# A change to a kernel

A Trainium2 kernel in raw Bass. Each change is traced through the code before it is run; then its result is given, and at the end why.

## The inputs

From the reference program:

~~~python
kernel_name = 'mk_conv_attn_hybrid_d2_conv_nchw384_r4_d7ed9b'
~~~

The reference program's inputs, by name, type and shape:

~~~text
x: float32 [16, 96, 16, 16]
L0_conv_w_i2s: float32 [192, 96, 1, 3]
L0_conv_w_s2s: float32 [192, 48, 1, 3]
L0_conv_w_skip: float32 [96, 48, 1, 1]
L0_conv_b_skip: float32 [96]
L1_attn_Wq: float32 [6, 96, 16]
L1_attn_Wk: float32 [6, 96, 16]
L1_attn_Wv: float32 [6, 96, 16]
L1_attn_Wp: float32 [96, 96]
L1_attn_bp: float32 [96]
L1_ffn_gate_w: float32 [96, 4]
L1_ffn_gate_b: float32 [4]
L1_ffn_w1: float32 [4, 96, 384]
L1_ffn_b1: float32 [4, 384]
L1_ffn_w2: float32 [4, 384, 96]
L1_ffn_b2: float32 [4, 96]
~~~

## The kernel

This version passes the check below. Parts that the changes do not touch are left out, as marked.

~~~python
from contextlib import ExitStack
import concourse.bass as bass
from concourse import mybir
F32 = mybir.dt.float32
F32R = mybir.dt.float32r
BF16 = mybir.dt.bfloat16
ALU = mybir.AluOpType
ACT = mybir.ActivationFunctionType
AX = mybir.AxisListType
B, C, ROWS, W = 16, 96, 16, 16
FEAT = 48
PADW = W + 1
HPADW = W + 2
GATE_M = 64 + FEAT
HALF = B // 2
HC = HALF * W
HEADS, HS = 6, 16
VW = 32
VB = 3 * VW + HS
TT = 128
SPB = 4
BT = SPB * TT
NBLK = B * ROWS * W // BT
STEPS = 2 * ROWS
E, HID = 4, 384
NCH = E * HID // 128
CPE = HID // 128
SCALE = float(C) ** -0.5
GATE_STEPS = 14
HG = (3, 2)
UNITS = [(a, t, h) for a in range(2) for t in range(2) for h in range(0, HEADS, HG[t])]
NU = len(UNITS)
TILE_END = [1 + max(u for u, (a, t, _) in enumerate(UNITS) if 2 * a + t == s) for s in range(SPB)]
FILL = [16, 3, 3, 2, 3, 3, 2, 2, 2, 0]
TAIL = SPB * NCH - sum(FILL)
TAIL_EARLY = min(TAIL, 9)
PT_ON_ACT = (1, 2, 4, 6, 8, 9)
EARLY_T0, EARLY_XT = 1, 4
def hybrid_kernel(nc, x, w_input, w_state, b_skip, wq, wk, wv, wp, bp,
                  gate_w, gate_b, w1, b1, w2, b2, ident, ident_bf, causal_bf, lower, out):
    with ExitStack() as ctx:
        def sb(name, shape, dt=F32):
            return ctx.enter_context(nc.sbuf_tensor(name, shape, dt))
        def bank(name):
            return ctx.enter_context(nc.psum_tensor(name, [128, 512], F32))
        def sem(name):
            return ctx.enter_context(nc.semaphore(name))
# ... lines 48 to 61 left out
        whi = sb("whi", [C, 2 * C + 128], F32R)
        wlo = sb("wlo", [C, 2 * C + 128], F32R)
# ... lines 64 to 97 left out
        x1hi = sb("x1hi", [C, BT], F32R)
        x1lo = sb("x1lo", [C, BT], F32R)
        x1f = sb("x1f", [C, BT])
        q_cur = sb("q_cur", [C, 2, BT], F32R)
        q_st = sb("q_st", [C, 2, BT], F32R)
        k_cur = sb("k_cur", [C, 2, BT], F32R)
        k_bd = sb("k_bd", [C, 2, 2, 2, 3, 2 * TT], F32R)
# ... lines 105 to 139 left out
        M = bank("M")
        A = bank("A")
        S = [bank("S0"), bank("S1")]
        T = bank("T")
        F = [bank("F0"), bank("F1"), bank("F2")]
        G = F + [A]
        L1 = [F[0], A, F[1], F[2]]
        L2 = [F[0], F[2], F[1], F[2]]
        K = [M, T]
        def last_chunk(bank):
            return max(c for c in range(NCH) if L1[c % 4] is bank)
# ... lines 151 to 154 left out
        q_ready = sem("q_ready")
        k_ready = sem("k_ready")
# ... lines 157 to 168 left out
        t0_done = sem("t0_done")
        x1hi_done = sem("x1hi_done")
        qhi_done = sem("qhi_done")
        khi_done = sem("khi_done")
        v_done = sem("v_done")
        exp_done = sem("exp_done")
# ... lines 175 to 183 left out
        ln1_aggr = sem("ln1_aggr")
        xh_done = sem("xh_done")
        x1lo_done = sem("x1lo_done")
        qlo_done = sem("qlo_done")
        klo_done = sem("klo_done")
        max_done = sem("max_done")
        rden_done = sem("rden_done")
# ... lines 191 to 193 left out
        ln2_aggr = sem("ln2_aggr")
        xh2_done = sem("xh2_done")
        x2lo_done = sem("x2lo_done")
        route_dve = sem("route_dve")
        comb = sem("comb")
        scaled = sem("scaled")
        rs1_step = sem("rs1_step")
        rs2_step = sem("rs2_step")
        tb_done = sem("tb_done")
        x1f_done = sem("x1f_done")
        t1p_done = sem("t1p_done")
        w_input_in = sem("w_input_in")
        w_rec_in = sem("w_rec_in")
        x_in = [sem(f"x_in{i}") for i in range(4)]
        w_in = sem("w_in")
        w1_in = sem("w1_in")
        t_staged = sem("t_staged")
        q_in = [sem("q_in0"), sem("q_in1")]
        q_in_first = [sem("q_in_first0"), sem("q_in_first1")]
        kbd_in = [[sem(f"kbd_in{a}{g}") for g in range(2)] for a in range(2)]
        y_out = sem("y_out")
        zeroed = sem("zeroed")
        w_dve = sem("w_dve")
        w_act = sem("w_act")
        W_REC, W_QK, W_ALL = 4, 5, 10
        N_WIN = 14
        block = ctx.enter_context(nc.Block())
        def x_row(r0):
            return x_pad[:, bass.ds(r0 * (B * PADW), B * PADW)].rearrange("p (b w) -> p b w", w=PADW)
        KBD = 6 * 16
        TRI = 3 * HS
        def out_parts(slot):
            return [divmod(i, NCH) for i in range(sum(FILL[:slot]), sum(FILL[:slot + 1]))]
        def wait_alone(eng, semaphore, value):
            if not isinstance(value, int):
                value = eng.snap(eng.to_reg(value))
            eng.wait_ge(zeroed, 5)
            eng.wait_ge(semaphore, value)
        def as_f32(ap):
            return ap.bitcast(F32)
        def queries_taken(eng, n, g):
            if isinstance(n, int) and n == 0:
                eng.wait_ge(q_in_first[g], 32)
            else:
                eng.wait_ge(q_in[g], 32 * n)
        def load_queries(eng, g, taken):
            for part in range(2):
                eng.dma_start(as_f32(q_st[part * TRI:(part + 1) * TRI, g, :]),
                              as_f32(q_cur[g * TRI:(g + 1) * TRI, part, :])).then_inc(taken[g], 16)
        @block.sync
        def _(sp):
            row = B * PADW
            sp.dma_start(win_sb[:], w_input).then_inc(w_input_in, 16)
            for i, (r0, r1) in enumerate(((0, 2), (2, 4), (4, 10), (10, ROWS))):
                sp.dma_start(x_pad[:, r0 * row:r1 * row], x[:, r0 * row:r1 * row]).then_inc(x_in[i], 16)
                if i == 0:
                    sp.dma_start(wst_sb[:], w_state).then_inc(w_rec_in, 16)
                if i == 1:
                    sp.dma_start(bsk_sb[:], b_skip).then_inc(w_rec_in, 16)
                if i == 3:
                    for dst, src in ((id_sb[:], ident), (idb_sb[:], ident_bf), (causal_sb[:], causal_bf),
                                     (lower_sb[:], lower), (wraw[:, 0:C], wq), (wraw[:, C:2 * C], wk),
                                     (wraw[:, 2 * C:], gate_w), (wv_sb[:], wv), (wp_sb[:], wp), (bp_sb[:], bp),
                                     (gb_sb[:], gate_b), (b1_sb[:], b1), (b2_sb[:], b2), (w2_sb[:], w2)):
                        sp.dma_start(dst, src).then_inc(w_in, 16)
                    sp.dma_start(w1raw, w1).then_inc(w1_in, 16)
            def stage(n):
                sp.dma_start(t_st[:], t_cm[:, bass.ds(n * BT, BT)]).then_inc(t_staged, 16)
            def load_keys(a, g):
                cols = slice(a * 2 * TT, (a + 1) * 2 * TT)
                for i in range(3):
                    h = 3 * g + i
                    rows_h = slice(h * HS, (h + 1) * HS)
                    upper, lower_ = slice(i * HS, (i + 1) * HS), slice(TRI + i * HS, TRI + (i + 1) * HS)
                    sp.dma_start(as_f32(k_bd[upper, a, :, g, i, :]), as_f32(k_cur[rows_h, :, cols])
                                 ).then_inc(kbd_in[a][g], 16)
                    sp.dma_start(as_f32(k_bd[lower_, a, 0, g, i, :]), as_f32(k_cur[rows_h, 0, cols])
                                 ).then_inc(kbd_in[a][g], 16)
            def store_y(n):
                wait_alone(sp, comb, 16 * n + 16)
                sp.dma_start(out[bass.ds(n, 1)].rearrange("a p s c -> p (a s) c"), y_sb[:]).then_inc(y_out, 16)
            def body(n, first=False, store=True, more=True):
                if first:
                    sp.wait_ge(klo_done, 1)
                    load_keys(0, 0)
                    load_keys(0, 1)
                else:
                    wait_alone(sp, scores_ready, NU * n)
                    wait_alone(sp, qlo_done, n + 1)
                    load_queries(sp, 0, q_in)
                    load_queries(sp, 1, q_in)
                    wait_alone(sp, klo_done, n + 1)
                    load_keys(0, 0)
                    load_keys(0, 1)
                if store:
                    store_y(n - 2)
                load_keys(1, 0)
                load_keys(1, 1)
                if more:
                    wait_alone(sp, tt_ready, n + 2)
                    stage(n + 2)
            sp.wait_ge(zeroed, 5)
            sp.wait_ge(t_half, STEPS)
            stage(1)
            body(0, first=True, store=False)
            body(1, store=False)
            with sp.Fori(2, NBLK - 2) as n:
                body(n)
            for n in range(NBLK - 2, NBLK):
                body(n, more=False)
            store_y(NBLK - 2)
            for s0, s1 in ((0, SPB - 1), (SPB - 1, SPB)):
                sp.wait_ge(comb, 16 * (NBLK - 1) + 4 * s1)
                sp.dma_start(out[NBLK - 1, :, s0:s1], y_sb[:, s0:s1]).then_inc(y_out, 16)
            sp.wait_ge(y_out, 16 * (NBLK + 1))
        @block.gpsimd
        def _(pool):
            nc.gpsimd.memset(h_pad[:], 0.0).then_inc(zeroed, 1)
            nc.gpsimd.memset(c2[:], 0.0).then_inc(zeroed, 1)
            nc.gpsimd.memset(as_f32(k_bd[:]), 0.0).then_inc(zeroed, 1)
            nc.gpsimd.memset(v_cur[:], 0.0).then_inc(zeroed, 1)
            nc.gpsimd.memset(nhalf[:], -0.5).then_inc(zeroed, 1)
            pool.wait_ge(zeroed, 5)
            def rstd1(n):
                wait_alone(pool, ln1_aggr, 4 * n + 4)
                nc.gpsimd.tensor_scalar(ve1[:], mv1[:, :, 1], 1e-5, None, ALU.add).then_inc(rs1_step, 1)
                pool.wait_ge(rs1_step, 2 * n + 1)
                nc.gpsimd.tensor_tensor(rs1[:], ve1[:], nhalf[:], ALU.pow).then_inc(rs1_step, 1)
            def rstd2(n, s):
                wait_alone(pool, ln2_aggr, 4 * n + s + 1)
                nc.gpsimd.tensor_scalar(ve2[:, s:s + 1], mv2[:, s, 1:2], 1e-5, None, ALU.add).then_inc(rs2_step, 1)
                pool.wait_ge(rs2_step, 8 * n + 2 * s + 1)
                nc.gpsimd.tensor_tensor(rs2[:, s:s + 1], ve2[:, s:s + 1], nhalf[:, 0:1], ALU.pow).then_inc(rs2_step, 1)
            def residual(n):
                pool.wait_ge(t0_done, n + 1)
                nc.gpsimd.tensor_tensor(tb[:], t0[:], bp_sb[:].unsqueeze(1).to_broadcast((128, SPB, C)),
                                        ALU.add).then_inc(tb_done, 1)
            def scale(n, u):
                wait_alone(pool, rden_done, NU * n + u + 1)
                _, t, _ = UNITS[u]
                nk = TT * (t + 1)
                for i in range(HG[t]):
                    p = p_sb[:, u % 3, i * nk:(i + 1) * nk]
                    last = nc.gpsimd.tensor_scalar(p, p, rden[:, u % 3, i:i + 1], 1.0, ALU.mult, ALU.mult)
                last.then_inc(scaled, 1)
            def x1_whole(n):
                wait_alone(pool, x1lo_done, n + 1)
                nc.gpsimd.tensor_tensor(x1f[:], as_f32(x1hi[:]), as_f32(x1lo[:]), ALU.add).then_inc(x1f_done, 1)
            def keep_t1(n, first):
                wait_alone(pool, t1_done, 4 * n + 4)
                if not first:
                    wait_alone(pool, comb, 16 * n)
                nc.gpsimd.tensor_copy(t1p[:], t1[:]).then_inc(t1p_done, 1)
            def body(n, first=False, last=False):
                scale(n, 0)
                for j in range(NU):
                    if j + 1 < NU:
                        scale(n, j + 1)
                    if j == EARLY_T0 + 1 and not last:
                        rstd1(n + 1)
                    for s in range(SPB - 1):
                        if j == TILE_END[s] + 1:
                            rstd2(n, s)
                rstd2(n, SPB - 1)
                keep_t1(n, first)
                if not last:
                    residual(n + 1)
                    x1_whole(n + 1)
            pool.wait_ge(w_in, 16 * N_WIN)
            rstd1(0)
            residual(0)
            x1_whole(0)
            pool.wait_ge(qlo_done, 1)
            load_queries(nc.gpsimd, 0, q_in_first)
            load_queries(nc.gpsimd, 1, q_in_first)
            body(0, first=True)
            with pool.Fori(1, NBLK - 1) as n:
                body(n)
            body(NBLK - 1, last=True)
        def take_pt(eng, n, u, first=False):
            t = UNITS[u][1]
            w = HG[t] * (t + 1) * TT
            eng.wait_ge(pt_ready, NU * n + u + 1)
            if u >= 2 or not first:
                eng.wait_ge(av_ready, NU * n + u - 1)
            copy = nc.scalar.copy if u in PT_ON_ACT else nc.vector.tensor_copy
            copy(pt_sb[:, u % 2, 0:w], T[:, 0:w]).then_inc(pt_done, 1)
        @block.scalar
        def _(act):
            def cell_gates(m, hb, src):
                act.wait_ge(gates_ready, m + 1)
                v = src[:, 0:2 * HC].rearrange("p (c n) -> p c n", c=2)
                nc.scalar.activation(t_fg[:, hb], v[64:64 + FEAT], ACT.Tanh, scale=0.5).then_inc(gates_tanh, 1)
                nc.scalar.activation(t_ig[:, hb], v[0:FEAT], ACT.Tanh, scale=0.5).then_inc(gates_tanh, 1)
            def cell_out(m, hb):
                act.wait_ge(cell_dve, 5 * m + 4)
                nc.scalar.activation(tc_sb[:, hb], c4[:, hb], ACT.Tanh, scale=0.25).then_inc(cell_tanh, 1)
            def rec0(it):
                for q in range(4):
                    m = 4 * it + q
                    cell_gates(m, q % 2, G[q])
                    cell_out(m, q % 2)
            rec0(0)
            with act.Fori(1, ROWS // 2) as it:
                rec0(it)
            act.wait_ge(w_in, 16 * N_WIN)
            nc.scalar.copy(whi[:], wraw[:]).then_inc(w_act, 1)
            def take_t0(n, first=False):
                act.wait_ge(tt_ready, n + 1)
                if not first:
                    act.wait_ge(tb_done, n)
                nc.scalar.copy(t0[:], M[:, 0:SPB * C].rearrange("p (s c) -> p s c", s=SPB)).then_inc(t0_done, 1)
            def take_x1(n):
                act.wait_ge(xt_ready, n + 1)
                nc.scalar.copy(x1hi[:], M[0:C, :]).then_inc(x1hi_done, 1)
            def take_q(n):
                act.wait_ge(q_ready, n + 1)
                nc.scalar.mul(q_cur[:, 0, :], S[0][0:C, :], SCALE).then_inc(qhi_done, 1)
            def take_k(n):
                act.wait_ge(k_ready, n + 1)
                nc.scalar.copy(k_cur[:, 0, :], S[1][0:C, :]).then_inc(khi_done, 1)
            def take_v(n):
                act.wait_ge(v_ready, n + 1)
                nc.scalar.copy(v_cur[:, :, :, 0:3 * VW].rearrange("p s b (u w) -> p s b u w", w=VW)[..., 0:HS],
                               M[:, 0:SPB * C].rearrange("p (s b u d) -> p s b u d", s=SPB, b=2, u=3)
                               ).then_inc(v_done, 1)
            def exps(n, u, first=False):
                act.wait_ge(max_done, NU * n + u + 1)
                if u >= 3 or not first:
                    act.wait_ge(pt_ready, NU * n + u - 2)
                _, t, _ = UNITS[u]
                nk = TT * (t + 1)
                for i in range(HG[t]):
                    last = nc.scalar.activation(p_sb[:, u % 3, i * nk:(i + 1) * nk], S[u % 2][:, i * nk:(i + 1) * nk],
                                                ACT.Exp, bias=nmax[:, u % 3, i:i + 1],
                                                accum_out=den[:, u % 3, i:i + 1])
                last.then_inc(exp_done, 1)
            def heads_out(n, s, first=False):
                act.wait_ge(av_ready, NU * n + TILE_END[s])
                if s or not first:
                    act.wait_ge(proj_ready, 4 * n + s)
                nc.scalar.copy(o_t[:], A[0:C, 0:TT]).then_inc(ot_done, 1)
            def body(n, first=False, last=False):
                if not first:
                    act.wait_ge(route_dve, GATE_STEPS * (n - 1) + 3)
                    nc.scalar.activation(ge[:], gd[:], ACT.Exp).then_inc(route_exp, 1)
                exps(n, 0, first)
                take_v(n)
                exps(n, 1, first)
                for j in range(NU):
                    for s in range(SPB - 1):
                        if j == TILE_END[s]:
                            heads_out(n, s, first)
                    if j in PT_ON_ACT:
                        take_pt(act, n, j, first)
                    if j + 2 < NU:
                        exps(n, j + 2, first)
                    if j == EARLY_T0 and not last:
                        take_t0(n + 1)
                    if j == EARLY_XT and not last:
                        take_x1(n + 1)
                heads_out(n, SPB - 1, first)
                if not last:
                    for per_sample in kbd_in:
                        for taken in per_sample:
                            act.wait_ge(taken, KBD * (n + 1))
                    for g in range(2):
                        queries_taken(act, n, g)
                    take_q(n + 1)
                    take_k(n + 1)
                act.wait_ge(x2t_ready, n + 1)
                nc.scalar.copy(x2hi[:], T[0:C, :]).then_inc(x2hi_done, 1)
                if not first:
                    act.wait_ge(y_ready, 4 * n)
                for c in range(NCH):
                    act.wait_ge(hid_ready, NCH * n + c + 1)
                    nc.scalar.activation(hid[:, c, :], L1[c % 4][:], ACT.Gelu, bias=b1_sb[:, c:c + 1]
                                         ).then_inc(gelu_done, 1)
                    if c == 3:
                        act.wait_ge(route_ready, n + 1)
                        nc.scalar.copy(gt_sb[:], M[0:E, :]).then_inc(route_copied, 1)
            take_t0(0, first=True)
            take_x1(0)
            take_k(0)
            take_q(0)
            nc.scalar.copy(b2t[:], b2_sb[:]).then_inc(w_act, 1)
            act.wait_ge(w1_in, 16)
            nc.scalar.copy(w1hi[:], w1raw).then_inc(w_act, 1)
            body(0, first=True)
            with act.Fori(1, NBLK - 1) as n:
                body(n)
            body(NBLK - 1, last=True)
            act.wait_ge(route_dve, GATE_STEPS * (NBLK - 1) + 3)
            nc.scalar.activation(ge[:], gd[:], ACT.Exp).then_inc(route_exp, 1)
        @block.vector
        def _(dve):
            V = nc.vector
            steps = [0]
            def setup_step(ins):
                steps[0] += 1
                ins.then_inc(w_dve, 1)
            dve.wait_ge(w_input_in, 16)
            setup_step(V.tensor_tensor(wi_sb[:, 1], wi_sb[:, 1], wim_sb[:], ALU.mult))
            dve.wait_ge(w_rec_in, 16 * 2)
            setup_step(V.tensor_scalar(wsa_sb[:], wsa_sb[:], 0.5, None, ALU.mult))
            setup_step(V.tensor_scalar(wsb_sb[:], wsb_sb[:], 0.5, None, ALU.mult))
            setup_step(V.scalar_tensor_tensor(wsk_sb[:], wsk_sb[:], 0.5, wskm_sb[:], ALU.mult, ALU.mult))
            dve.wait_ge(zeroed, 2)
            def split_qk_weights():
                dve.wait_ge(w_act, 1)
                setup_step(V.tensor_tensor(wlo[:], wraw[:], as_f32(whi[:]), ALU.subtract))
            def split_expert_weights():
                setup_step(V.memset(as_f32(ones2[:]), 1.0))
                dve.wait_ge(w_act, 2)
                setup_step(V.tensor_tensor(b2l[:], b2_sb[:], as_f32(b2t[:]), ALU.subtract))
                setup_step(V.tensor_scalar(b2p[:], as_f32(b2t[:]), id_sb[0:2, 0:1], None, ALU.mult))
                dve.wait_ge(w_act, 3)
                setup_step(V.tensor_tensor(w1lo[:], w1raw, as_f32(w1hi[:]), ALU.subtract))
                dve.wait_ge(w_dve, W_ALL - 1)
                setup_step(V.scalar_tensor_tensor(b2hl[:], b2l[:], id_sb[0:2, 1:2], b2p[:], ALU.mult, ALU.add))
                assert steps[0] == W_ALL
            def cell(m, hb):
                dve.wait_ge(gates_tanh, 2 * m + 1)
                V.tensor_scalar(g1[:, hb], t_fg[:, hb, 1], 1.0, None, ALU.add).then_inc(cell_dve, 1)
                V.scalar_tensor_tensor(fc[:, hb], t_fg[:, hb, 0], 1.0, c2[:, hb], ALU.add, ALU.mult).then_inc(cell_dve, 1)
                dve.wait_ge(gates_tanh, 2 * m + 2)
                dve.wait_ge(cell_dve, 5 * m + 1)
                V.scalar_tensor_tensor(ig[:, hb], t_ig[:, hb, 1], 1.0, g1[:, hb], ALU.add, ALU.mult).then_inc(cell_dve, 1)
                dve.wait_ge(cell_dve, 5 * m + 3)
                V.tensor_tensor(c4[:, hb], fc[:, hb], ig[:, hb], ALU.add).then_inc(cell_dve, 1)
                dve.wait_ge(cell_dve, 5 * m + 4)
                V.tensor_scalar(c2[:, hb], c4[:, hb], 0.5, None, ALU.mult).then_inc(cell_dve, 1)
            def cell_h(m, hb, first=False):
                dve.wait_ge(cell_tanh, m + 1)
                if not first:
                    dve.wait_ge(skip_ready, m - 1)
                o = t_ig[:, hb, 0].rearrange("p (b w) -> p b w", w=W)
                t = tc_sb[:, hb].rearrange("p (b w) -> p b w", w=W)
                bs = slice(hb * HALF, (hb + 1) * HALF)
                V.scalar_tensor_tensor(h_pad[0:FEAT, bs, 1:1 + W], o, 1.0, t, ALU.add, ALU.mult).then_inc(h_ready, 1)
                V.scalar_tensor_tensor(h_pad[64:64 + FEAT, bs, 0:W], o, 1.0, t, ALU.add, ALU.mult).then_inc(h_ready, 1)
            def add_skip(m, hb, row):
                dve.wait_ge(skip_ready, m + 1)
                bs = slice(hb * HALF, (hb + 1) * HALF)
                dst = t_cm[:].rearrange("p (b t) -> p b t", t=ROWS * W)[:, bs, bass.ds(row * W, W)]
                V.scalar_tensor_tensor(dst, K[hb][0:C, 0:HC].rearrange("p (b w) -> p b w", w=W),
                                       bsk_sb[:, 0:1], x_row(row)[:, bs, 1:], ALU.add, ALU.add).then_inc(t_half, 1)
            def rec0(it, first):
                for q in range(4):
                    m, hb = 4 * it + q, q % 2
                    cell(m, hb)
                    cell_h(m, hb, first=first and q < 2)
                    if q >= 2 or not first:
                        add_skip(m - 2, hb, 2 * it + q // 2 - 1)
# ... lines 548 to 556 left out
            def norm1(n):
                dve.wait_ge(t0_done, n + 1)
                for s in range(SPB):
                    V.bn_stats(st1[:, s], t0[:, s]).then_inc(ln1_stats, 1)
                wait_alone(dve, ln1_stats, 4 * n + 4)
                for s in range(SPB):
                    V.bn_aggr(mv1[:, s], st1[:, s]).then_inc(ln1_aggr, 1)
            def normalize1(n):
                dve.wait_ge(rs1_step, 2 * n + 2)
                for s in range(SPB):
                    V.tensor_scalar(xh[:, s], t0[:, s], mv1[:, s, 0:1], rs1[:, s:s + 1],
                                    ALU.subtract, ALU.mult).then_inc(xh_done, 1)
            def x1_rest(n):
                dve.wait_ge(x1hi_done, n + 1)
                V.tensor_tensor(x1lo[:], M[0:C, :], as_f32(x1hi[:]), ALU.subtract).then_inc(x1lo_done, 1)
            def q_rest(n):
                dve.wait_ge(qhi_done, n + 1)
                V.scalar_tensor_tensor(q_cur[:, 1, :], S[0][0:C, :], SCALE, as_f32(q_cur[:, 0, :]), ALU.mult, ALU.subtract
                                       ).then_inc(qlo_done, 1)
            def k_rest(n):
                dve.wait_ge(khi_done, n + 1)
                V.tensor_tensor(k_cur[:, 1, :], S[1][0:C, :], as_f32(k_cur[:, 0, :]), ALU.subtract
                                ).then_inc(klo_done, 1)
            def row_max(n, u):
                _, t, _ = UNITS[u]
                nk = TT * (t + 1)
                dve.wait_ge(scores_ready, NU * n + u + 1)
                V.tensor_reduce(nmax[:, u % 3, 0:HG[t]], S[u % 2][:, 0:HG[t] * nk].rearrange("p (h k) -> p h k", k=nk),
                                AX.X, ALU.max, negate=True).then_inc(max_done, 1)
            def recip(n, u):
                dve.wait_ge(exp_done, NU * n + u + 1)
                hg = HG[UNITS[u][1]]
                V.reciprocal(rden[:, u % 3, 0:hg], den[:, u % 3, 0:hg]).then_inc(rden_done, 1)
            def attn_residual(n, s, first=False):
                dve.wait_ge(proj_ready, 4 * n + s + 1)
                dve.wait_ge(tb_done, n + 1)
                if s == 0 and not first:
                    dve.wait_ge(t1p_done, n)
                V.tensor_tensor(t1[:, s], M[:, 0:C], tb[:, s], ALU.add).then_inc(t1_done, 1)
                dve.wait_ge(t1_done, 4 * n + s + 1)
                V.bn_stats(st2[:, s], t1[:, s]).then_inc(ln2_stats, 1)
                wait_alone(dve, ln2_stats, 4 * n + s + 1)
                V.bn_aggr(mv2[:, s], st2[:, s]).then_inc(ln2_aggr, 1)
            def normalize2(n, s):
                dve.wait_ge(rs2_step, 8 * n + 2 * s + 2)
                V.tensor_scalar(xh2[:, s], t1[:, s], mv2[:, s, 0:1], rs2[:, s:s + 1],
                                ALU.subtract, ALU.mult).then_inc(xh2_done, 1)
            def route(n, part):
                base = GATE_STEPS * n
                ej = (128, SPB, E, E)
# ... lines 607 to 643 left out
            def combine(n, s, first):
                dve.wait_ge(y_ready, 4 * n + s + 1)
                dve.wait_ge(t1p_done, n + 1)
                if s == 0 and not first:
                    dve.wait_ge(y_out, 16 * n)
                for e in range(E):
                    if e:
                        dve.wait_ge(comb, 16 * n + 4 * s + e)
                    V.scalar_tensor_tensor(y_sb[:, s], L2[s][:, e * C:(e + 1) * C], gw[:, s, e:e + 1],
                                           t1p[:, s] if e == 0 else y_sb[:, s], ALU.mult, ALU.add).then_inc(comb, 1)
            def body(n, first=False, second=False, last=False):
                if not first:
                    route(n - 1, 1)
                recip(n, 0)
                if first:
                    row_max(0, 1)
                else:
                    route(n - 1, 2)
                for j in range(NU):
                    if j + 2 < NU:
                        row_max(n, j + 2)
                    if j + 1 < NU:
                        recip(n, j + 1)
                    if j not in PT_ON_ACT:
                        take_pt(dve, n, j, first)
                    if j == EARLY_XT + 1 and not last:
                        x1_rest(n + 1)
                    if not first and j:
                        for s, c in out_parts(j - 1):
                            if c == NCH - 1:
                                combine(n - 1, s, second)
                    if not last:
                        if j == EARLY_T0 + 1:
                            norm1(n + 1)
                        if j == EARLY_T0 + 2:
                            normalize1(n + 1)
                    for s in range(SPB - 1):
                        if j == TILE_END[s] + 1:
                            attn_residual(n, s, first)
                        if j == TILE_END[s] + 2:
                            normalize2(n, s)
                attn_residual(n, SPB - 1)
                if not last:
                    q_rest(n + 1)
                normalize2(n, SPB - 1)
                if not last:
                    k_rest(n + 1)
                dve.wait_ge(x2hi_done, n + 1)
                V.tensor_tensor(x2lo[:], T[0:C, :], as_f32(x2hi[:]), ALU.subtract).then_inc(x2lo_done, 1)
                if not first:
                    for s in range(sum(FILL[:-1]) // NCH, SPB):
                        combine(n - 1, s, second)
                route(n, 0)
                if not last:
                    row_max(n + 1, 0)
                    row_max(n + 1, 1)
# ... lines 700 to 716 left out
        def _(pe):
            mm = nc.tensor.matmul
            def split3(dst, hi_l, lo_l, hi_r, lo_r, stop=True, **kw):
                mm(dst, hi_l, hi_r, start=True, stop=False, **kw)
                mm(dst, hi_l, lo_r, start=False, stop=False, **kw)
                return mm(dst, lo_l, hi_r, start=False, stop=stop, **kw)
            def input_part(m, q, row, ready=False, fresh=False):
                bs = slice(q % 2 * HALF, (q % 2 + 1) * HALF)
                if not fresh:
                    pe.wait_ge(gates_tanh, 2 * m - 6)
                xr = x_row(row)
                for c in range(2):
                    for tap in range(2):
                        last = mm(G[q][0:GATE_M, c * HC:(c + 1) * HC], wi_sb[:, tap, c], xr[:, bs, tap:tap + W],
                                  start=(c == 0 and tap == 0), stop=ready, skip_group_check=True)
                if ready:
                    last.then_inc(gates_ready, 1)
            def state_part(m, q):
                bs = slice(q % 2 * HALF, (q % 2 + 1) * HALF)
                pe.wait_ge(h_ready, 2 * m - 2)
                for c in range(2):
                    d = G[q][0:GATE_M, c * HC:(c + 1) * HC]
                    mm(d, wsa_sb[:, c], h_pad[:, bs, 0:W], start=False, stop=False, skip_group_check=True)
                    last = mm(d, wsb_sb[:, c], h_pad[:, bs, 2:2 + W], start=False, stop=True, skip_group_check=True)
                last.then_inc(gates_ready, 1)
            def skip(m, hb, fresh=False):
                bs = slice(hb * HALF, (hb + 1) * HALF)
                if not fresh:
                    pe.wait_ge(t_half, m - 1)
                mm(K[hb][0:C, 0:HC], wsk_sb[:], h_pad[:, bs, 1:1 + W], start=True, stop=True).then_inc(skip_ready, 1)
            def half_step(m, q, row, fresh=False, more=True):
                state_part(m, q)
                skip(m - 2, q % 2, fresh)
                if more:
                    input_part(m + 2, (q + 2) % 4, row + 1)
            pe.wait_ge(w_dve, 1)
            pe.wait_ge(x_in[0], 16)
            for m in range(4):
                input_part(m, m, m // 2, ready=m < 2, fresh=True)
            pe.wait_ge(w_dve, W_REC)
            pe.wait_ge(zeroed, 2)
# ... lines 758 to 764 left out
                    half_step(4 * it + q, q, 2 * it + q // 2)
            for m in range(STEPS - 4, STEPS):
                half_step(m, m % 4, m // 2, more=m < STEPS - 2)
            def keep_clock(count):
                for _ in range(count):
                    mm(F[0][:, 0:HG[0] * TT], idb_sb[:], causal_sb[:], start=True, stop=True)
            pe.wait_ge(w_in, 16 * N_WIN)
            pe.wait_ge(gates_tanh, 2 * STEPS - 6)
            for hb in range(2):
                keep_clock((6, 8)[hb])
                pe.wait_ge(h_ready, 2 * STEPS - 2 + 2 * hb)
                skip(STEPS - 2 + hb, hb)
            keep_clock(2)
            def tokens_first(n):
                src = t_cm if isinstance(n, int) and n == 0 else t_st
                if src is t_st:
                    pe.wait_ge(t_staged, 16 * n)
                for s in range(SPB):
                    last = nc.tensor.transpose(M[:, s * C:(s + 1) * C], src[:, s * TT:(s + 1) * TT], id_sb[0:C, 0:C])
                last.then_inc(tt_ready, 1)
            def channels_first(n):
                pe.wait_ge(xh_done, 4 * n + 4)
                for s in range(SPB):
                    last = nc.tensor.transpose(M[0:C, s * TT:(s + 1) * TT], xh[:, s], id_sb[:])
                last.then_inc(xt_ready, 1)
            def project_q(n):
                pe.wait_ge(x1lo_done, n + 1)
                split3(S[0][0:C, :], whi[:, 0:C], wlo[:, 0:C], x1hi[:], x1lo[:]).then_inc(q_ready, 1)
            def project_k(n):
                split3(S[1][0:C, :], whi[:, C:2 * C], wlo[:, C:2 * C], x1hi[:], x1lo[:]).then_inc(k_ready, 1)
            def project_v(n):
                pe.wait_ge(x1f_done, n + 1)
                for s in range(SPB):
                    last = mm(M[:, s * C:(s + 1) * C], x1f[:, s * TT:(s + 1) * TT], wv_sb[:], start=True, stop=True)
                last.then_inc(v_ready, 1)
            def scores(n, u):
                a, t, h0 = UNITS[u]
                nh, nk, s = HG[t], TT * (t + 1), 2 * a + t
                if u >= 2:
                    pe.wait_ge(exp_done, NU * n + u - 1)
                elif u == 0:
                    pe.wait_ge(qlo_done, n + 1)
                    pe.wait_ge(klo_done, n + 1)
                if u < 2:
                    queries_taken(pe, n, u)
                if t == 0:
                    pe.wait_ge(kbd_in[a][h0 // 3], KBD * (n + 1))
                dst = S[u % 2][:, 0:nh * nk].rearrange("p (h k) -> p h k", k=nk)
                ts = slice(s * TT, (s + 1) * TT)
                for g in range(h0 // 3, (h0 + nh - 1) // 3 + 1):
                    i0, i1 = max(h0 - 3 * g, 0), min(h0 + nh - 3 * g, 3)
                    d = dst[:, 3 * g + i0 - h0:3 * g + i1 - h0]
                    mm(d, q_st[:, g, ts], k_bd[:, a, 0, g, i0:i1, 0:nk], start=(3 * g + i0 == h0), stop=False,
                       skip_group_check=True)
                    mm(d, q_st[:, g, ts], k_bd[:, a, 1, g, i0:i1, 0:nk], start=False, stop=False,
                       skip_group_check=True)
                mm(dst[:, :, nk - TT:nk], idb_sb[:], causal_sb[:, 0:nh, :], start=False, stop=True, skip_group_check=True
                   ).then_inc(scores_ready, 1)
            def probs_t(n, u, first=False):
                pe.wait_ge(scaled, NU * n + u + 1)
                if u:
                    pe.wait_ge(pt_done, NU * n + u)
                elif not first:
                    pe.wait_ge(x2lo_done, n)
                t = UNITS[u][1]
                for i in range(HG[t] * (t + 1)):
                    last = nc.tensor.transpose(T[:, i * TT:(i + 1) * TT], p_sb[:, u % 3, i * TT:(i + 1) * TT], id_sb[:])
                last.then_inc(pt_ready, 1)
            def values(n, u, first=False):
                a, t, h0 = UNITS[u]
                s = 2 * a + t
                pe.wait_ge(pt_done, NU * n + u + 1)
                if u == 0:
                    pe.wait_ge(v_done, n + 1)
                if h0 == 0:
                    if s or not first:
                        pe.wait_ge(ot_done, 4 * n + s)
                    if s == 0 and not first:
                        pe.wait_ge(gelu_done, NCH * (n - 1) + last_chunk(A) + 1)
                for kt in range(t + 1):
                    for i in range(HG[t]):
                        h = h0 + i
                        c0 = (i * (t + 1) + kt) * TT
                        v = v_cur[:, 2 * a + kt].rearrange("p b w -> p (b w)")[:, h * VW:(h + 1) * VW]
                        last = mm(A[VW * (h % 3):VW * (h % 3) + VW, 0:TT], v, pt_sb[:, u % 2, c0:c0 + TT],
                                  start=(kt == 0 and h < 3), stop=(kt == t and h >= 3), skip_group_check=True)
                last.then_inc(av_ready, 1)
            def project_out(n, s):
                pe.wait_ge(ot_done, 4 * n + s + 1)
                mm(M[:, 0:C], o_t[:], wp_sb[:], start=True, stop=True).then_inc(proj_ready, 1)
            def expert_out(n, parts):
                for s, c in parts:
                    dst = L2[s]
                    if c == 0:
                        if s == 3:
                            pe.wait_ge(comb, 16 * n + 8)
                        else:
                            pe.wait_ge(gelu_done, NCH * n + last_chunk(dst) + 1)
                        mm(dst[:, 0:E * C], ones2[:], b2hl[:], start=True, stop=False, skip_group_check=True)
                    if s == 0:
# ... lines 865 to 870 left out
            def expert_hidden(n, chunks, first):
                for c in chunks:
# ... lines 873 to 882 left out
                    if c == 0:
                        pe.wait_ge(x2lo_done, n + 1)
                    mm(dst, w1hi[:, cs], x2lo[:], start=False, stop=True).then_inc(hid_ready, 1)
            def body(n, first=False, last=False):
                tail = [divmod(i, NCH) for i in range(SPB * NCH - TAIL, SPB * NCH)]
                for j in range(NU):
# ... lines 889 to 906 left out
                    for s in range(SPB - 1):
                        if j == TILE_END[s] + 1:
# ... lines 909 to 913 left out
                            elif s == 0:
                                pe.wait_ge(t0_done, n + 2)
                            elif s == 1:
                                pe.wait_ge(x1lo_done, n + 2)
                            else:
                                pe.wait_ge(t1_done, 4 * n + s)
                            project_out(n, s)
                if not last:
                    pe.wait_ge(exp_done, NU * n + NU)
                    project_q(n + 1)
                values(n, NU - 1, first)
                if not last:
                    project_k(n + 1)
                pe.wait_ge(t1_done, 4 * n + 3)
                project_out(n, SPB - 1)
                if not first:
                    expert_out(n - 1, tail[0:TAIL_EARLY])
                if first:
                    keep_clock(16)
                pe.wait_ge(xh2_done, 4 * n + 4)
                pe.wait_ge(pt_done, NU * n + NU)
                for s in range(SPB):
                    ins = nc.tensor.transpose(T[0:C, s * TT:(s + 1) * TT], xh2[:, s], id_sb[:])
                ins.then_inc(x2t_ready, 1)
                if not first:
# ... lines 939 to 942 left out
                expert_hidden(n, range(0, 3), first)
                pe.wait_ge(t1_done, 4 * n + 4)
                split3(M[:], whi[:, 2 * C:], wlo[:, 2 * C:], x2hi[:], x2lo[:]).then_inc(route_ready, 1)
                expert_hidden(n, range(3, 6), first)
                wait_alone(pe, route_copied, n + 1)
                for s in range(SPB):
                    ins = nc.tensor.transpose(M[:, s * E:(s + 1) * E], gt_sb[:, s * TT:(s + 1) * TT], id_sb[0:E, 0:E])
                ins.then_inc(route_t_ready, 1)
                expert_hidden(n, range(6, 9), first)
                if not last:
                    scores(n + 1, 0)
                expert_hidden(n, range(9, NCH), first)
                if not last:
                    pe.wait_ge(route_dve, GATE_STEPS * n + 1)
                    project_v(n + 1)
                    scores(n + 1, 1)
            pe.wait_ge(t_half, STEPS)
            tokens_first(0)
            keep_clock(20)
            pe.wait_ge(t0_done, 1)
            channels_first(0)
            keep_clock(5)
            pe.wait_ge(w_dve, W_QK)
            pe.wait_ge(x1lo_done, 1)
            project_k(0)
            project_q(0)
            project_v(0)
            keep_clock(24)
            scores(0, 0)
            keep_clock(6)
            scores(0, 1)
            body(0, first=True)
            with pe.Fori(1, NBLK - 1) as n:
                body(n)
            body(NBLK - 1, last=True)
            for s in range(SPB):
                expert_out(NBLK - 1, [(s, c) for c in range(NCH)])
def kernel(x, L0_conv_w_i2s, L0_conv_w_s2s, L0_conv_w_skip, L0_conv_b_skip, L1_attn_Wq, L1_attn_Wk, L1_attn_Wv,
           L1_attn_Wp, L1_attn_bp, L1_ffn_gate_w, L1_ffn_gate_b, L1_ffn_w1, L1_ffn_b1, L1_ffn_w2, L1_ffn_b2):
    import ml_dtypes
    import numpy as np
    import concourse.bacc as bacc
    from concourse.bass_utils import run_bass_kernel_spmd
    f = np.float32
    bf = ml_dtypes.bfloat16
    GROUP = 3
    a = {}
    xp = np.zeros((C, ROWS, B, PADW), f)
    xp[:, :, :, 1:] = np.asarray(x).transpose(1, 2, 0, 3)
    a["x"] = xp.reshape(C, -1)
    per = FEAT // GROUP
# ... lines 994 to 999 left out
    group = np.arange(C) * GROUP // C
    seen = (np.repeat(np.arange(GROUP), per)[None, :] >= group[:, None]).astype(f)
    wi_mask = np.zeros((C, 2, GATE_M), f)
    for g in range(4):
# ... lines 1004 to 1011 left out
    wk_skip[0:FEAT] = np.asarray(L0_conv_w_skip)[:, :, 0, 0].T
    skip_mask[0:FEAT] = group[None, :] >= (np.arange(FEAT) * GROUP // FEAT)[:, None]
    a["w_state"] = np.concatenate([ws_a.reshape(GATE_M, -1), ws_b.reshape(GATE_M, -1), wk_skip, skip_mask], axis=1)
    a["b_skip"] = np.asarray(L0_conv_b_skip).reshape(C, 1)
    a["wq"], a["wk"], a["wv"] = (np.asarray(z).transpose(1, 0, 2).reshape(C, C)
                                 for z in (L1_attn_Wq, L1_attn_Wk, L1_attn_Wv))
    a["wp"] = np.asarray(L1_attn_Wp).reshape(2, 3, HS, C).transpose(1, 0, 2, 3).reshape(C, C)
    a["bp"] = np.broadcast_to(np.asarray(L1_attn_bp), (128, C))
    gw = np.zeros((C, 128), f)
    gw[:, 0:E] = np.asarray(L1_ffn_gate_w)
    a["gate_w"] = gw
    a["gate_b"] = np.broadcast_to(np.tile(np.asarray(L1_ffn_gate_b), SPB), (128, SPB * E))
# ... lines 1024 to 1036 left out
    for name, v in a.items():
        v = np.ascontiguousarray(v)
        arrays[f"in_{name}"] = v
        args[name] = nc.dram_tensor(f"in_{name}", v.shape, mybir.dt.from_np(v.dtype), kind="ExternalInput").ap()
    args["out"] = nc.dram_tensor("out_y", (NBLK, 128, SPB, C), F32, kind="ExternalOutput").ap()
# ... lines 1042 to 1046 left out
~~~

## The check

Each version is built for the chip and then run in the instruction-level simulator with its race detector on. The run must end, and the outputs must be finite and agree with the reference within bounds. A version can fail by a data race, a semaphore race, a deadlock, NaN or inf, wrong values, a read of memory that it has not written, or a refusal by the build. The simulator fills memory that was never written with NaN and refuses most reads of bytes that still belong to an earlier tile. The race detector takes semaphore waits and drains, with what follows from them, as order. Queue order serves between TensorE's matmuls and transposes, except in the row-tile case below; on another engine it does not order a compute instruction's write after an earlier compute instruction's read, whatever the distance. It also counts as data races, when nothing orders them, two engines on one PSUM bank and 32-partition quadrant, reads included; two matmuls from different row tiles of one tiling mode into one bank and quadrant; and two Pool instructions in which different Q7 cores both read or both write the same 16 partitions, the cores being counted from each operand's start partition. A wait on an engine's compute instruction covers its earlier compute instructions. Most reads of SBUF or PSUM bytes last written under another tensor's name are refused, padding included.

## Change 1, to the kernel above

~~~diff
--- before.py
+++ after.py
@@ -236,10 +236,24 @@
                 eng.wait_ge(q_in_first[g], 32)
             else:
                 eng.wait_ge(q_in[g], 32 * n)
-        def load_queries(eng, g, taken):
-            for part in range(2):
+        def load_queries(eng, g, taken, parts=(0, 1)):
+            for part in parts:
                 eng.dma_start(as_f32(q_st[part * TRI:(part + 1) * TRI, g, :]),
                               as_f32(q_cur[g * TRI:(g + 1) * TRI, part, :])).then_inc(taken[g], 16)
+        def load_keys(eng, a, g, n=None):
+            cols = slice(a * 2 * TT, (a + 1) * 2 * TT)
+            if n is not None:
+                wait_alone(eng, khi_done, n + 1)
+            for below in ((True, False) if n is not None else (False, True)):
+                if n is not None and not below:
+                    wait_alone(eng, klo_done, n + 1)
+                for i in range(3):
+                    rows_h = slice((3 * g + i) * HS, (3 * g + i + 1) * HS)
+                    if below:
+                        dst, src = k_bd[TRI + i * HS:TRI + (i + 1) * HS, a, 0, g, i, :], k_cur[rows_h, 0, cols]
+                    else:
+                        dst, src = k_bd[i * HS:(i + 1) * HS, a, :, g, i, :], k_cur[rows_h, :, cols]
+                    eng.dma_start(as_f32(dst), as_f32(src)).then_inc(kbd_in[a][g], 16)
         @block.sync
         def _(sp):
             row = B * PADW
@@ -259,36 +273,24 @@
                     sp.dma_start(w1raw, w1).then_inc(w1_in, 16)
             def stage(n):
                 sp.dma_start(t_st[:], t_cm[:, bass.ds(n * BT, BT)]).then_inc(t_staged, 16)
-            def load_keys(a, g):
-                cols = slice(a * 2 * TT, (a + 1) * 2 * TT)
-                for i in range(3):
-                    h = 3 * g + i
-                    rows_h = slice(h * HS, (h + 1) * HS)
-                    upper, lower_ = slice(i * HS, (i + 1) * HS), slice(TRI + i * HS, TRI + (i + 1) * HS)
-                    sp.dma_start(as_f32(k_bd[upper, a, :, g, i, :]), as_f32(k_cur[rows_h, :, cols])
-                                 ).then_inc(kbd_in[a][g], 16)
-                    sp.dma_start(as_f32(k_bd[lower_, a, 0, g, i, :]), as_f32(k_cur[rows_h, 0, cols])
-                                 ).then_inc(kbd_in[a][g], 16)
             def store_y(n):
                 wait_alone(sp, comb, 16 * n + 16)
                 sp.dma_start(out[bass.ds(n, 1)].rearrange("a p s c -> p (a s) c"), y_sb[:]).then_inc(y_out, 16)
             def body(n, first=False, store=True, more=True):
                 if first:
-                    sp.wait_ge(klo_done, 1)
-                    load_keys(0, 0)
-                    load_keys(0, 1)
+                    load_keys(sp, 0, 0, n)
                 else:
                     wait_alone(sp, scores_ready, NU * n)
                     wait_alone(sp, qlo_done, n + 1)
                     load_queries(sp, 0, q_in)
                     load_queries(sp, 1, q_in)
                     wait_alone(sp, klo_done, n + 1)
-                    load_keys(0, 0)
-                    load_keys(0, 1)
+                    load_keys(sp, 0, 0)
+                    load_keys(sp, 0, 1)
                 if store:
                     store_y(n - 2)
-                load_keys(1, 0)
-                load_keys(1, 1)
+                load_keys(sp, 1, 0)
+                load_keys(sp, 1, 1)
                 if more:
                     wait_alone(sp, tt_ready, n + 2)
                     stage(n + 2)
@@ -361,11 +363,9 @@
                     x1_whole(n + 1)
             pool.wait_ge(w_in, 16 * N_WIN)
             rstd1(0)
+            x1_whole(0)
+            load_keys(nc.gpsimd, 0, 1, 0)
             residual(0)
-            x1_whole(0)
-            pool.wait_ge(qlo_done, 1)
-            load_queries(nc.gpsimd, 0, q_in_first)
-            load_queries(nc.gpsimd, 1, q_in_first)
             body(0, first=True)
             with pool.Fori(1, NBLK - 1) as n:
                 body(n)
@@ -476,6 +476,11 @@
             take_x1(0)
             take_k(0)
             take_q(0)
+            for g in range(2):
+                load_queries(act, g, q_in_first, parts=(0,))
+            act.wait_ge(qlo_done, 1)
+            for g in range(2):
+                load_queries(act, g, q_in_first, parts=(1,))
             nc.scalar.copy(b2t[:], b2_sb[:]).then_inc(w_act, 1)
             act.wait_ge(w1_in, 16)
             nc.scalar.copy(w1hi[:], w1raw).then_inc(w_act, 1)
@@ -783,8 +788,8 @@
                     last = nc.tensor.transpose(M[:, s * C:(s + 1) * C], src[:, s * TT:(s + 1) * TT], id_sb[0:C, 0:C])
                 last.then_inc(tt_ready, 1)
             def channels_first(n):
-                pe.wait_ge(xh_done, 4 * n + 4)
                 for s in range(SPB):
+                    pe.wait_ge(xh_done, 4 * n + s + 1)
                     last = nc.tensor.transpose(M[0:C, s * TT:(s + 1) * TT], xh[:, s], id_sb[:])
                 last.then_inc(xt_ready, 1)
             def project_q(n):
@@ -961,15 +966,19 @@
             keep_clock(20)
             pe.wait_ge(t0_done, 1)
             channels_first(0)
-            keep_clock(5)
+            keep_clock(3)
             pe.wait_ge(w_dve, W_QK)
+            pe.wait_ge(x1hi_done, 1)
+            for dst, cols in ((S[1], slice(C, 2 * C)), (S[0], slice(0, C))):
+                mm(dst[0:C, :], whi[:, cols], x1hi[:], start=True, stop=False)
+                mm(dst[0:C, :], wlo[:, cols], x1hi[:], start=False, stop=False)
             pe.wait_ge(x1lo_done, 1)
-            project_k(0)
-            project_q(0)
+            for dst, cols, ready in ((S[1], slice(C, 2 * C), k_ready), (S[0], slice(0, C), q_ready)):
+                mm(dst[0:C, :], whi[:, cols], x1lo[:], start=False, stop=True).then_inc(ready, 1)
             project_v(0)
-            keep_clock(24)
+            keep_clock(16)
             scores(0, 0)
-            keep_clock(6)
+            keep_clock(3)
             scores(0, 1)
             body(0, first=True)
             with pe.Fori(1, NBLK - 1) as n:
~~~

### Trace

1. The hunks in order.
- `load_queries` gains `parts`; a shared `load_keys(eng, a, g, n=None)` appears (q_cur, q_st, k_cur, k_bd, kbd_in, khi_done, klo_done).
- SP: the local `load_keys` is removed. `body(0)` now loads only (0,0) in split order, then (1,0) and (1,1).
- Pool prologue: `x1_whole(0)`, then `load_keys(nc.gpsimd, 0, 1, 0)`, then `residual(0)`. The qlo_done wait and both query loads go away.
- ScalarE prologue: after `take_q(0)`, query DMAs for part 0, a wait on qlo_done, then part 1, on q_in_first.
- PE: `channels_first` waits on xh_done once per tile.
- PE prologue: a wait on x1hi_done, four matmuls into S[1] and S[0], a wait on x1lo_done, two closing matmuls, and fewer keep_clock matmuls.

2. Key counts. For n = 0, `below` is True first: three DMAs, a wait on klo_done 1, three more. That gives 6 × 16 = 96 = KBD on kbd_in[0][0] from SP and 96 on kbd_in[0][1] from Pool. Each kbd_in[1][g] also gets 96 from SP. PE waits `KBD * (n + 1)` = 96. For n = 1 the SP path uses n=None, with six more per semaphore, reaching 192. The last trip also adds 96. The counts agree.

3. Does kbd_in[0][1], raised first by Pool and later by SP, allow a mixed count? SP in `body(1)` first waits `scores_ready, NU * 1`. PE reached that count only after its own wait for kbd_in[0][1] >= 96, so all Pool increments landed before the first SP increment. No wait can be met by the wrong set. The Trainium skill, on DMA bandwidth and descriptors, advises a dedicated semaphore that is 0 at first DMA use. Whether the builder enforces this for two issuing engines is not printed, so it remains a small residual risk.

4. Key data. The lower copy reads `k_cur[rows_h, 0, cols]`, written by `take_k(0)`, whose increment is khi_done. `wait_alone(eng, khi_done, n + 1)` stands before it. The upper copy reads both parts and follows klo_done 1. During the lower DMA, `k_rest` writes only `k_cur[:, 1, :]`, which is disjoint. The zeroing of k_bd is closed by `eng.wait_ge(zeroed, 5)`. For i = 2 the lower rows are 80 to 95 and the upper rows are 32 to 47, inside C = 96. `take_k(1)` overwrites k_cur only after all four kbd_in waits. SP's later `load_keys(sp, 1, 0)` and `(1, 1)` follow its klo_done wait inside the first call. This place closes.

5. Pool reorder. `x1_whole(0)` waits x1lo_done, and klo_done comes from DVE after ScalarE's `take_k(0)`. Neither needs tb_done. `take_t0(1)` needs tb_done 1 but runs inside ScalarE's body(0), after Pool is free to run residual(0). PE's hi matmuls need x1hi_done and the last pair x1lo_done, both produced from M after `channels_first`. No cycle appears.

6. Query counts. q_in_first[g] receives 16 for part 0 and 16 for part 1, total 32, which `queries_taken` awaits for n = 0. Nobody else raises it now. The destination q_st[0:48, g] and q_st[48:96, g] is disjoint across the four DMAs, and SP rewrites it only after scores_ready reaches NU.

7. Query source, part 0. The ScalarE order is now:
`act.wait_ge(q_ready, 1)`
`nc.scalar.mul(q_cur[:, 0, :], S[0][0:C, :], SCALE).then_inc(qhi_done, 1)`
`load_queries(act, g, q_in_first, parts=(0,))` for g = 0, 1
`act.wait_ge(qlo_done, 1)`.
The question is what orders the DMA read of q_cur[0:48, 0, :] and q_cur[48:96, 0, :] after the mul. The mul signals qhi_done, but ScalarE does not wait for that before issuing. The only printed waiter in this chain is DVE's `q_rest`. The wait on qlo_done would cover the mul through q_rest, but it stands after both part-0 DMAs.

8. Could queue order close it? The mul is an engine instruction, while the DMA is issued by the sequencer and carried out by the SDMA engines. The Trainium skill's PSUM page says the sequencer waits only for earlier instructions to be dispatched, not completed. Its DMA page says a semaphore wait for a DMA has to happen on the issuing sequencer before dispatch. The mul covers 512 columns, so by the ScalarE rate it needs about 0.43 µs plus its fixed part, and the DMA is issued without awaiting it. Earlier waits do not help: q_ready precedes the mul, and `take_k(0)` waits on k_ready. No drain stands between. The write of q_cur part 0 and the DMA read of the same bytes are unordered. The removed Pool form had `pool.wait_ge(qlo_done, 1)` in front of all four loads, so this guard went with the move for part 0.

9. Query source, part 1. It reads q_cur[:, 1, :], written by q_rest, after `act.wait_ge(qlo_done, 1)`. This is ordered. Later rewrites of q_cur by `take_q(1)` follow queries_taken(act, 0, g) at 32, so write-after-read is closed too.

10. `channels_first`: for n = 0 the waits are 1, 2, 3, 4; for n = 1 they are 5, 6, 7, 8. Each tile reads only xh[:, s], and DVE increments in tile order. Readers of M before it: ScalarE's `take_t0` is covered because the first xh step follows t0_done. An attn_residual read earlier on DVE is covered, since a wait on a DVE instruction covers its predecessors and the four normalize1 writes are consecutive. At n = 0 PE's transposes may overlap only normalize1, which touches SBUF. This closes.

11. PE prologue. S[1] gets whi·x1hi (start), wlo·x1hi, then whi·x1lo (stop); S[0] likewise. The sum has the same three terms as split3. The two open groups lie in different banks, so the `start` on S[0] does not clear S[1]'s bits. whi and wlo are covered by `w_dve, W_QK`, and x1hi by x1hi_done. DVE's concurrent x1_rest reads M, not S. project_v overwrites M after x1f_done, which follows x1lo_done. k_ready and q_ready each rise once. This closes.

12. Weighing. The deciding fault is certain in the code: the ScalarE-issued part-0 query DMAs read q_cur while nothing awaits the ScalarE mul that writes it. A race detector that counts semaphore waits and drains should report it in the prologue, before attention begins. On a chip, bytes that the mul has not yet written turning up in q_st would be a consequence of the same gap. The kbd_in[0][1] sharing ranks far below. The forecast is a data race on q_cur.

Verdict before the run: it fails with a data race (chance of passing: 7 in 100).

### Result

The version failed with a data race.

~~~text
RaceCondition: Single-core race (core 0)
READ(q_cur) without proper synchronization with prior op WRITE(q_cur) which is Activation instruction #101, but this READ is only synchronized with Activation instructions through #99. The current op is SDMA packets on HWDGE queue of Activation (qActDynamicHW) engines 0,1,2,3,4,5,6,7,8,9,10,11,12,13,14,15 (#0 on engine 0).
Prior Instruction I-737 : ACT Activation wait:S[q_ready]>=1 out=[dt.float32r@q_cur_set:[[1024, 96], [1, 512]]] in=[dt.float32@S0_set:[[512, 96], [1, 512]], 0, 0.10206207261596575, 0] func=ActivationFunctionType.Identity  update:S[qhi_done]++1
Current Instruction I-738 : ACT DMACopy out=[dt.float32@q_st_set:[[1024, 48], [1, 512]]] in=[dt.float32@q_cur_set:[[1024, 48], [1, 512]]] queue=qActDynamicHW mode=Copy oob_is_err=True cce_op=AluOpType.bypass single_packet=False ant_dge_precooked=False  update:S[q_in_first0]+=16
~~~

## Trying a fix

Steps 7 and 8 found this fault. Activation instruction #101 (I-737) is `take_q(0)`'s write of q_cur; I-738 is the first part-0 query DMA, ordered only through #99. Its issuer needs `qhi_done` at 1; waiting there keeps part 0 ahead of qlo_done.

~~~diff
--- before.py
+++ after.py
@@ -477,4 +477,5 @@
             take_k(0)
             take_q(0)
+            act.wait_ge(qhi_done, 1)
             for g in range(2):
                 load_queries(act, g, q_in_first, parts=(0,))
~~~

The mul itself raises qhi_done to 1, so one wait orders both part-0 DMAs after their source's write, and no count changes. The mul precedes the wait on ScalarE, so the wait cannot deadlock. What remains is the left-out DVE prologue: split_expert_weights placed before q_rest(0) would deadlock with ScalarE's qlo_done wait. The shared kbd_in semaphore is ordered by scores_ready. A pass is likely. Chance of passing: 88 in 100.

The patched version stopped with an error in the simulator.

~~~text
RuntimeError: Attempt to update semaphore #168 kbd_in01 but it's being used by a software dma
~~~

### A second try, on top of the first

The q_cur race is no longer reported; a refusal that it hid now shows. Semaphore #168, kbd_in01, is `kbd_in[0][1]`. Change 1's `load_keys(nc.gpsimd, 0, 1, 0)` raises it six times by 16 from Pool, whose DMAs are software-generated. SP's `load_keys(sp, 0, 1)` in `body(1)` then raises the same semaphore by hardware-generated DMAs, likely the refused update. Step 3 showed the counts ordered, but left this sharing as a small risk. The software loads need their own semaphore, as q_in_first had when Pool issued those. SP then supplies only 96 per later block, so for that pair PE and ScalarE must await the new semaphore at 96 for block 0 and kbd_in[0][1] at KBD * n after it. Moving the loads off Pool would undo more.

~~~diff
--- before.py
+++ after.py
@@ -212,4 +212,5 @@
         q_in_first = [sem("q_in_first0"), sem("q_in_first1")]
         kbd_in = [[sem(f"kbd_in{a}{g}") for g in range(2)] for a in range(2)]
+        kbd_in_first = sem("kbd_in_first")
         y_out = sem("y_out")
         zeroed = sem("zeroed")
@@ -241,5 +242,13 @@
                 eng.dma_start(as_f32(q_st[part * TRI:(part + 1) * TRI, g, :]),
                               as_f32(q_cur[g * TRI:(g + 1) * TRI, part, :])).then_inc(taken[g], 16)
-        def load_keys(eng, a, g, n=None):
+        def keys_taken(eng, n, a, g):
+            if (a, g) != (0, 1):
+                eng.wait_ge(kbd_in[a][g], KBD * (n + 1))
+            elif isinstance(n, int) and n == 0:
+                eng.wait_ge(kbd_in_first, KBD)
+            else:
+                eng.wait_ge(kbd_in[a][g], KBD * n)
+        def load_keys(eng, a, g, n=None, taken=None):
+            taken = kbd_in[a][g] if taken is None else taken
             cols = slice(a * 2 * TT, (a + 1) * 2 * TT)
             if n is not None:
@@ -254,5 +263,5 @@
                     else:
                         dst, src = k_bd[i * HS:(i + 1) * HS, a, :, g, i, :], k_cur[rows_h, :, cols]
-                    eng.dma_start(as_f32(dst), as_f32(src)).then_inc(kbd_in[a][g], 16)
+                    eng.dma_start(as_f32(dst), as_f32(src)).then_inc(taken, 16)
         @block.sync
         def _(sp):
@@ -365,5 +374,5 @@
             rstd1(0)
             x1_whole(0)
-            load_keys(nc.gpsimd, 0, 1, 0)
+            load_keys(nc.gpsimd, 0, 1, 0, kbd_in_first)
             residual(0)
             body(0, first=True)
@@ -455,7 +464,7 @@
                 heads_out(n, SPB - 1, first)
                 if not last:
-                    for per_sample in kbd_in:
-                        for taken in per_sample:
-                            act.wait_ge(taken, KBD * (n + 1))
+                    for a in range(2):
+                        for g in range(2):
+                            keys_taken(act, n, a, g)
                     for g in range(2):
                         queries_taken(act, n, g)
@@ -815,5 +824,5 @@
                     queries_taken(pe, n, u)
                 if t == 0:
-                    pe.wait_ge(kbd_in[a][h0 // 3], KBD * (n + 1))
+                    keys_taken(pe, n, a, h0 // 3)
                 dst = S[u % 2][:, 0:nh * nk].rearrange("p (h k) -> p h k", k=nk)
                 ts = slice(s * TT, (s + 1) * TT)
~~~

Each key semaphore now has one issuer. Pool brings kbd_in_first to 96; SP brings kbd_in[0][1] to 96 in block 1, matching KBD * n, and the other three keep KBD * (n + 1). Loop indices are never the integer 0, so they take the later branch. SP's rewrite still follows PE's wait through scores_ready. The risks are a left-out wait on kbd_in[0][1], which would hang, and one more semaphore. A pass is likely. Chance of passing: 88 in 100.

The patched version passed the check.

The pass confirms both repairs together. The separate key semaphore had no run without the `qhi_done` wait, and the patched version was not run on a chip. Both faults are cured: the read follows its write, and each key semaphore has one issuer. The cost is one more semaphore and a wait of ScalarE's queue for its own mul; the overlap of the part-0 DMAs with that mul was the fault itself. The first forecast's possible deadlock and the second's possible hang rest on guesses at left-out lines; neither appeared.

## Why change 1 failed

Two rules decide the case. The first, from the race message and step 8, is that a DMA follows an engine's write only if its issuing sequencer first waits for that write's completion, directly, through a chain of waits or by a drain. Before the change, all four loads stood on Pool behind `pool.wait_ge(qlo_done, 1)`, a count that `q_rest` raises after its own wait for the mul.

The second, from the second message, is that the simulator refuses a hardware-generated DMA's update of a semaphore that a software DMA uses, even where the counts are ordered. The message does not name the updater, but SP's DMAs are the only other updates of `kbd_in[0][1]`, and Pool's six updates of `kbd_in_first` passed. Before the change SP alone raised the key semaphores, and Pool's loads had `q_in_first` to themselves.

A chip is exposed to the first fault: the sequencer awaits only dispatch of earlier engine instructions, and SDMA then reads SBUF on its own, so bytes that the mul has not yet written can be loaded as queries. No run on a chip shows whether the timing makes it happen. The second fault is a refusal by the simulator, and its run does not show what a chip would do with the shared semaphore.

The trace in hindsight. Steps 7 and 8 decided the first failure: they name the mul, the part-0 DMAs and the missing wait. The message settles that same-queue issue on ScalarE does not order them.

Step 3 was right about the order of the counts, but the small risk that it left open was real. Step 12 ranked that sharing "far below"; once the race was gone, the second run was refused for it.

Step 10's "An attn_residual read earlier on DVE is covered" holds for the reads issued before normalize1, but the step misses the read of the same loop trip. With EARLY_T0 = 1 and TILE_END[0] = 2, `normalize1(n + 1)` and `attn_residual(n, 0)` both fall at j = 3, and normalize1 is issued first, so the awaited xh_done counts do not cover that read of M. What orders it likely lies in PE lines left out; the patched version passed with this code.

To carry over. When a DMA is moved to another queue, even that of the engine that computes its source, check that this queue waits before the DMA for the producer's completion, by the producer's own semaphore, by a count that follows from it or by a drain. A wait that guarded all the moved loads must still precede each of them, or be replaced by a wait or an explicit drain that orders that load after its own producer. When a load moves between Pool and a hardware DMA queue, check also that its completion semaphore is not shared with the other kind.
